# A change to a kernel

A Trainium2 kernel in raw Bass. Each change is traced through the code before it is run; then its result is given, and at the end why.

## The inputs

From the reference program:

~~~python
kernel_name = 'mk_conv_preact_d2_conv_nchw768_32eb48'
~~~

The reference program's inputs, by name, type and shape:

~~~text
x: float32 [2, 768, 64, 64]
L0_conv_in_proj_w: float32 [1536, 768]
L0_conv_conv_w: float32 [1536, 1, 3, 3]
L0_conv_conv_b: float32 [1536]
L0_conv_x_proj_w: float32 [56, 1536]
L0_conv_dt_w: float32 [1, 1536, 48]
L0_conv_dt_b: float32 [1, 1536]
L0_conv_A_log: float32 [1, 1536, 4]
L0_conv_D_param: float32 [1, 1536]
L0_conv_ln_g: float32 [1536]
L0_conv_ln_b: float32 [1536]
L0_conv_out_proj_w: float32 [768, 1536]
L1_conv_W_qkv: float32 [768, 768]
L1_conv_W_out: float32 [768, 768]
L1_conv_temp: float32 [12, 1]
~~~

## The kernel

This version passes the check below. Parts that the changes do not touch are left out, as marked.

~~~python
from contextlib import ExitStack
import concourse.bass as bass
from concourse import mybir
from concourse.alu_op_type import AluOpType as ALU
F32 = mybir.dt.float32
F32R = mybir.dt.float32r
ACT = mybir.ActivationFunctionType
AX = mybir.AxisListType
P = 128
EXPSET = "natural_log_exp_and_others"
SPSET = "softplus"
SILUSET = "silu_and_others"
def wait(eng, sem, value):
    if value > 0:
        eng.wait_ge(sem, value)
def mean_var(vec, v, nc, s, sums, squares, n, own, tmp, shift_scale, shift_bias):
    m, q, r, d = (tmp[:, i:i + 1] for i in range(8, 12))
    nc.vector.reduce_sum(m, sums, AX.X).then_inc(s, 1)
    nc.vector.reduce_sum(q, squares, AX.X).then_inc(s, 1)
    nc.vector.reciprocal(r, shift_scale).then_inc(s, 1)
    vec.wait_ge(s, v + 3)
    nc.vector.tensor_scalar(own[:, 0:1], m, 1.0 / n, None, ALU.mult).then_inc(s, 1)
    nc.vector.tensor_scalar(q, q, r, 1.0 / n, ALU.mult, ALU.mult).then_inc(s, 1)
    nc.vector.tensor_mul(d, shift_bias, r).then_inc(s, 1)
    vec.wait_ge(s, v + 6)
    nc.vector.tensor_mul(q, q, r).then_inc(s, 1)
    nc.vector.tensor_add(d, d, own[:, 0:1]).then_inc(s, 1)
    vec.wait_ge(s, v + 8)
    nc.vector.tensor_mul(d, d, d).then_inc(s, 1)
    vec.wait_ge(s, v + 9)
    nc.vector.tensor_sub(own[:, 1:2], q, d).then_inc(s, 1)
    vec.wait_ge(s, v + 10)
# ... lines 33 to 71 left out
        nc.scalar.activation(half, lg, ACT.Exp, scale=-0.5).then_inc(a, 1)
    return vector_steps, tensor_steps, scalar_steps
GN_V, GN_P, GN_A = 11, 2, 2
def build(nc, x, win, wout, xpw, dtw, cw, cols, alog, wqkv, wo2, temp, quad_d, pick_d, sel_d, selb_d,
          ident_d, out):
    B, C, H, W = x.shape
    T = H * W
    ROWS = 8
    N = ROWS * W
    CPB = H // ROWS
    NCH = B * CPB
    XT = C // P
    K = win.shape[0]
    NT = NCH * K
    R = dtw.shape[0]
    NS = 4
    PW = W + 2
    XTR = x.rearrange("b (p t) h w -> b p t (h w)", t=XT)
    OUTR = out.rearrange("b (p t) h w -> b p t (h w)", t=XT)
    x1_d = nc.dram_tensor("x1_scratch", [B, P, XT, T], F32).ap()
    woc_d = nc.dram_tensor("wout_scratch", [XT, P, K, P], F32).ap()
    bc_d = nc.dram_tensor("bc_scratch", [NCH, 2 * NS, N], F32).ap()
    q_d = nc.dram_tensor("q_scratch", [B, XT, CPB, P, N], F32).ap()
    with ExitStack() as keep:
        def sbk(name, shape):
            return keep.enter_context(nc.sbuf_tensor(name, shape, F32))
        quad = sbk("quad", [P, P])
        gsc = sbk("gsc", [P, 2 * B])
        gbi = sbk("gbi", [P, 2 * B])
        stats1 = sbk("stats1", [P, CPB * XT, 6])
# ... lines 102 to 112 stand in the diff
    (B, C, T, N, ROWS, W, CPB, NCH, XT, K, NT, R, NS, PW) = (
        g[n] for n in "B C T N ROWS W CPB NCH XT K NT R NS PW".split())
    XTR, x1_d, woc_d, bc_d = g["XTR"], g["x1_d"], g["woc_d"], g["bc_d"]
    quad, gsc, gbi, stats1, gtmp = g["quad"], g["gsc"], g["gbi"], g["stats1"], g["gtmp"]
    sum1, sq1 = g["sum1"], g["sq1"]
    DI = K * P
    with ExitStack() as ctx:
        def sb(name, shape):
            return ctx.enter_context(nc.sbuf_tensor(name, shape, F32))
# ... lines 122 to 134 left out
        H2 = C // 2
        NB = T // 512
# ... lines 137 to 160 stand in the diff
            return ctx.enter_context(nc.psum_tensor(name, shape, F32))
        p_in, p_cv, p_ln, p_op = (ps("p_" + n, [P, N]) for n in "in cv ln op".split())
        p_dt, p_da = ps("p_dt", [P, 2, N]), ps("p_da", [P, 2, N])
        p_sq, p_y = (p_ln[0:32, :], p_ln[32:64, :]), (p_ln[64:96, :], p_ln[96:P, :])
        def sem(name):
            return ctx.enter_context(nc.semaphore(name))
        s_win = [sem(f"s_win{n}") for n in range(NW)]
        s_wor = [sem(f"s_wor{n}") for n in range(NO)]
        s_xin, s_bw, s_b, s_c = sem("s_xin"), sem("s_bw"), sem("s_b"), [sem("s_c0"), sem("s_c1")]
        s_gv, s_gp, s_ga, s_st = sem("s_gv1"), sem("s_gp1"), sem("s_ga1"), sem("s_st1")
        s_xs = [sem(f"s_xst{n}") for n in range(4)]
        s_xrl = [sem(f"s_xrl{n}") for n in range(NX)]
        s_xrs = [sem(f"s_xrs{n}") for n in range(NX)]
# ... lines 174 to 181 left out
        L_CONV, S_SP, L_CH, L_SCAN, L_Y, L_SQ = 2, 15, 16, 17, 18, 19
        NSP = 4
        S_XP, S_LN, S_OP = (12, 13, 14), 31, 31
        S_OV = S_OP + 2
        CL = NCH - 1
        CE = CL - 1
        S_E = S_OP + K * CE
        HE = 2 * XT * CE
        OE = XT * CE
# ... lines 191 to 208 left out
        params = [(At[:], g["alog"]), (cwt[:], g["cw"]), (quad[:], g["quad_d"]), (fold[:], g["ident_d"]), (ident0[:], g["ident_d"]),
                  (swap[0:64, :], g["ident_d"][64:P, :]), (swap[64:P, :], g["ident_d"][0:64, :]),
                  (dtt[0:R, :].rearrange("r (j p) -> r j p", p=P), dtw2[0]),
                  (dtt[64:64 + R, :].rearrange("r (j p) -> r j p", p=P), dtw2[1])]
        PAR = 16 * (len(params) + 1)
        WIN = 16
# ... lines 215 to 230 stand in the diff
            if S_SP - 1 <= S <= S_SP:
                return [0] if S < S_SP else []
# ... lines 233 to 238 left out
        def chunk_at(S, rel):
            c, r = divmod(S - rel, K)
            return c if r == 0 and 0 <= c < NCH else None
# ... lines 242 to 263 left out
        def same_bank(i):
            return i - 2 if i <= 2 * K else i - 1
# ... lines 266 to 271 stand in the diff
            return max(i + 1 - K, 0)
        def zeros(i):
# ... lines 274 to 277 left out
        def cols_of(c):
            k = c % CPB
            lo = 0 if c == 0 else (ROWS * k + 1) * W
            hi = T if k == CPB - 1 else (ROWS * (k + 1) + 1) * W
            return lo, hi
        def joint(c):
            return c % CPB == CPB - 1 and c < CL
        def joints(c):
            return max(c, 0) // CPB if not joint(c) else c // CPB + 1
        def ucol(i):
            return UY[:, i % NU, :]
        TAPS = [(dy, dx) for dy in range(3) for dx in range(3) if (dy, dx) not in ((1, 1), (2, 1), (2, 2))]
# ... lines 290 to 314 left out
        with nc.Block() as block:
            @block.sync
            def _(sp):
# ... lines 318 to 351 left out
                for S in range(SLOTS):
# ... lines 353 to 410 left out
                    if S == NT + 2:
                        sp.wait_ge(s_tap, len(TAPS) * NT)
# ... lines 413 to 418 stand in the diff
                        sp.dma_start(x1_d[B - 1, :, m, T - 2 * N:T - N], x_e(m)).then_inc(s_xsl, 16)
                    if S == S_E:
                        sp.wait_ge(s_op, HE)
# ... lines 422 to 432 left out
            def _(pe):
# ... lines 434 to 450 left out
                def x_proj(c, q, S):
                    pe.wait_ge(s_silu, 3 * c + q + 1)
                    wait(pe, s_delta, K * c)
                    wait(pe, s_rstd, norms_before(S))
                    for k in range(4 * q, 4 * q + 4):
                        h = k % 2
                        last = nc.tensor.matmul(p_dt[64 * h:64 * h + 64, 0, :], xpt[:, k, :], ucol(c * K + k),
                                                start=(k < 2), stop=(k >= K - 2))
                        if k >= K - 2:
                            last.then_inc(s_xp, 1)
                def in_proj(i, fold_of, pair_of, S):
# ... lines 462 to 469 stand in the diff
                    n = N if joint(c) else hi - lo - off
# ... lines 471 to 476 stand in the diff
                            delta_pair(pair_of, S)
                        last = nc.tensor.matmul(bank_in(i)[:, 0:n], WR[:, i % NW, t, :], XN[:, t, off:off + n],
# ... lines 479 to 566 left out
                for S in range(SLOTS):
# ... lines 568 to 580 left out
                    if to_fold is not None and not inside:
# ... lines 582 to 590 stand in the diff
                        delta_pair(pairs[0], S)
                    c, m, h = half_at(S)
                    if c is not None and S % K == 0:
                        out_proj(c, m, range(h * HALF, (h + 1) * HALF))
# ... lines 595 to 633 left out
                    if c is not None:
                        pe.wait_ge(s_nt, 4 * (c + 1))
                        for tb in range(N // P):
                            last = nc.tensor.matmul(norm_bank(c)[:, 1, tb * P:(tb + 1) * P],
                                                    rst[:, tb:tb + 1].broadcast_to([P, P]), ident0[:],
                                                    start=True, stop=True)
# ... lines 640 to 645 stand in the diff
                            x_proj(c, q, S)
                    if new is not None and S % K == 0:
# ... lines 648 to 653 stand in the diff
            def _(act):
                nc.scalar.preload_act_table_set(EXPSET)
                act.wait_ge(s_zero, 1)
# ... lines 657 to 669 left out
                nc.scalar.activation(MEANS, p_da[:, :, 0:H2], ACT.Copy).then_inc(s_lv, 1)
                for k in range(3, 8):
# ... lines 672 to 678 stand in the diff
                    if c < 2:
                        src = o
                        if c == 0:
                            act.wait_ge(s_xin, 16)
                        else:
# ... lines 684 to 690 stand in the diff
                            for k in range(8, K):
# ... lines 692 to 699 stand in the diff
                          .then_inc(s_xn, 1)
                def decay(i, n):
                    j = i % K
                    act.wait_ge(s_delta, i + 1)
                    wait(act, s_cm, NS * i + n - 1)
                    nc.scalar.activation(p_da[:, n % 2, :], DL[:, i % ND, :], ACT.Exp,
                                         scale=At[:, j * NS + n:j * NS + n + 1]).then_inc(s_da, 1)
# ... lines 707 to 727 left out
                def x_dbl(c):
                    act.wait_ge(s_xf, c + 1)
                    nc.scalar.activation(XD[:], p_dt[:, 1, :], ACT.Copy).then_inc(s_xd, 1)
# ... lines 731 to 739 left out
                def evacuate(i):
# ... lines 741 to 755 left out
                    if k < CPB - 1:
                        wait(act, s_hin, hins(i))
                        nc.scalar.activation(HA[:, j], rows(bank_in(i)[:, N - 2 * W:N]), ACT.Copy).then_inc(s_hout, 1)
# ... lines 759 to 764 stand in the diff
                    nc.scalar.activation(mean, p_op[:, 0:1], ACT.Copy).then_inc(s_ga, 1)
                    nc.scalar.activation(dev, p_op[:, 0:1], ACT.Identity, bias=own_m, scale=-1.0).then_inc(s_ga, 1)
                    act.wait_ge(s_ga, GN_A + 2)
                    nc.scalar.activation(gtmp[:, 7:8], dev, ACT.Square).then_inc(s_ga, 1)
                    act.wait_ge(s_ga, GN_A + 3)
                    nc.scalar.activation(dev, gtmp[:, 7:8], ACT.Identity, bias=own_v).then_inc(s_ga, 1)
                def norm1_scale():
                    mean, var, lg, half, t = (gtmp[:, n:n + 1] for n in range(3, 8))
                    scale, bias = gsc[:, 1:2], gbi[:, 1:2]
# ... lines 774 to 791 left out
                for S in range(SLOTS):
# ... lines 793 to 797 left out
                    if c is not None:
                        act.wait_ge(s_rsb, c + 1)
                        wait(act, s_oa, XT * c)
                        nc.scalar.activation(RS[:], norm_bank(c)[:, 1, :], ACT.Copy).then_inc(s_rstd, 1)
# ... lines 802 to 807 stand in the diff
                        act.wait_ge(s_vev, b + 1)
                        wait(act, s_hin, hins(b))
                        wait(act, s_zero, zeros(b))
                        wait(act, s_rowev, first_rows(b))
                        wait(act, s_tap, len(TAPS) * b)
# ... lines 813 to 830 stand in the diff
                        nc.scalar.activation(ucol(i), ucol(i), ACT.Copy, scale=Dp[:, i % K:i % K + 1])\
# ... lines 832 to 839 stand in the diff
                    if i is not None:
                        keep_state(i, 0)
                        act.wait_ge(s_scp, 2 * i + 1)
                        decay(i, 2)
# ... lines 844 to 856 left out
                    if len(pairs) == 1 and (S % 4 == 1 or S < S_SP):
                        nc.scalar.preload_act_table_set(SPSET)
                        softplus(pairs[0])
# ... lines 860 to 865 stand in the diff
                    if S % 4 > 1:
                        r = None
                    if r is not None:
# ... lines 869 to 872 left out
                        nc.scalar.activation(JK[:], XR[:, r % NX, :], ACT.Square, bias=gbi[:, bb:bb + 1],
                                             scale=gsc[:, bb:bb + 1],
# ... lines 875 to 895 left out
                    if pairs:
# ... lines 897 to 911 stand in the diff
                    if new is not None and S % K == 0:
# ... lines 913 to 915 left out
                for r in range(XT * CL, XT * NCH):
                    act.wait_ge(s_ov, r + 1)
                    wait(act, s_bn, r)
# ... lines 919 to 924 stand in the diff
                pool.wait_ge(s_zero, 1)
                pool.wait_ge(s_set, SET_B)
                for k in range(K):
# ... lines 928 to 933 stand in the diff
                        gi = G[:, y % NG]
# ... lines 935 to 958 stand in the diff
                    if y is not None:
                        pool.wait_ge(s_ns2, y + 1)
                        pool.wait_ge(s_skip, y + 1)
                        nc.gpsimd.tensor_tensor(ucol(y), ucol(y), gi[:, 0], ALU.add).then_inc(s_y, 1)
# ... lines 963 to 970 left out
            def _(vec):
# ... lines 972 to 1008 left out
                def residual_add(r):
                    m = r % XT
                    vec.wait_ge(s_oa, r + 1)
                    vec.wait_ge(s_xrl[r % NX], 16 * (r // NX + 1))
                    bb, k = divmod(r // XT, CPB)
# ... lines 1014 to 1019 stand in the diff
                    else:
                        vec.wait_ge(s_op, HE + 2 * (m - 2) + 2)
                    vec.wait_ge(s_rstd, CL)
                    nc.vector.tensor_tensor(bank_e(m), bank_e(m), RS[:], ALU.mult).then_inc(s_oa, 1)
# ... lines 1024 to 1053 left out
                for S in range(SLOTS):
# ... lines 1055 to 1088 left out
                    if a is not None:
                        scan(a, 2)
# ... lines 1091 to 1096 stand in the diff
                        nc.vector.tensor_tensor(tst[:, 3, :], tcol(c, 4), tst[:, 2, :], ALU.mult).then_inc(s_nt, 1)
                        vec.wait_ge(s_nt, 4 * c + 1)
                        nc.vector.tensor_tensor(tcol(c, 5), tcol(c, 4), tst[:, 3, :], ALU.mult).then_inc(s_nt, 1)
# ... lines 1100 to 1115 left out
                def add_last(r):
                    m = r % XT
                    n = m * CPB + CPB - 1
                    vec.wait_ge(s_oa, r + 1)
# ... lines 1120 to 1125 stand in the diff
def layer1(nc, g):
    (B, C, T, N, CPB, XT) = (g[n] for n in "B C T N CPB XT".split())
    x1_d, q_d, OUTR = g["x1_d"], g["q_d"], g["OUTR"]
    quad, gsc, gbi, gtmp = g["quad"], g["gsc"], g["gbi"], g["gtmp"]
    sum1, sq1 = g["sum1"], g["sq1"]
    NH = 12
    TB = N // P
    NXH, NSQ, NJ, NRX, NXS = 10, 4, 3, 4, 3
    UC = B * CPB
    UNITS = 2 * UC
# ... lines 1136 to 1144 stand in the diff
        LT = sb("logits_t", [P, N])
        PT = sb("pi_t", [P, N], F32R)
        selb = sb("selb", [P, C], F32R)
        n2 = sb("n2", [P, B, XT, CPB])
# ... lines 1149 to 1152 left out
        lsel = sb("lsel", [P, XT, 32])
        fsel = sb("fsel", [P, NH])
        ident = sb("ident", [P, P])
        mx = sb("mx", [P, 4, TB])
# ... lines 1157 to 1163 stand in the diff
        p_pb, p_lt, p_pt = banks[:, 3:5, :], banks[:, 5, :], banks[:, 6, :]
# ... lines 1165 to 1180 stand in the diff
            return group_norm_scale(nc.vector, nc.tensor, nc.scalar, nc, (s_gv, s_gp, s_ga),
                                    None, CPB * XT, gtmp, p_sm, quad[:], 1e-5,
                                    gsc[:, B + b:B + b + 1], gbi[:, B + b:B + b + 1])
        def f32(ap):
            return ap.bitcast(F32)
        def hi(h):
            return XH[:, h % NXH, 0, :]
# ... lines 1188 to 1194 stand in the diff
            return divmod(u % UC, CPB)
        def soft(u):
# ... lines 1197 to 1201 left out
        def wait_used(eng, h):
            if h >= 0:
                u, q = divmod(h, XT)
                if q == XT - 1:
                    eng.wait_ge(s_acc, XT * (u + 1))
                else:
                    eng.wait_ge(s_mm, (XT - 1) * u + q + 1)
# ... lines 1209 to 1217 stand in the diff
                    if m >= 2:
                        sp.wait_ge(s_oh, m - 1)
                        sp.wait_ge(s_ol, m - 1)
                    sp.dma_start(WR[:, m % 2], g["wo2"][:, :, m * P:(m + 1) * P]).then_inc(s_wor[m % 2], 16)
                def load_tile(u, q):
                    if u >= UNITS:
                        return
                    h = XT * u + q
                    b, k = bk(u)
                    if is_c(u):
                        wait_used(sp, h - NXH)
                        n = h - XT * UC
                        sp.wait_ge(s_qs[n % NJ], 16 * (n // NJ + 1))
                        src = q_d[b, q, k]
                    else:
                        wait(sp, s_lo, h - NXS + 1)
                        src = x1_d[b, :, q, k * N:(k + 1) * N]
                    sp.dma_start(raw(h), src).then_inc(s_xl[h % NXH], 16)
                def load_x1(u, m):
# ... lines 1237 to 1242 left out
                    elif r < NXS:
                        sp.wait_ge(s_ol, XT)
# ... lines 1245 to 1255 stand in the diff
                for n in range(4):
                    sp.dma_start(fsel[32 * n:32 * n + NH, :], g["ident_d"][0:NH, 0:NH]).then_inc(s_par, 16)
                sp.dma_start(tmpc[:], g["temp"]).then_inc(s_par, 16)
                sp.dma_start(sel[:], g["sel_d"]).then_inc(s_par, 16)
# ... lines 1260 to 1321 left out
            def _(pe):
# ... lines 1323 to 1415 left out
                def products(u, ms):
                    for q in range(XT):
                        h = XT * u + q
                        for m in ms:
# ... lines 1420 to 1429 left out
                            last = nc.tensor.matmul(bank(m), WX[:, m, q, 1, :], hi(h), start=False,
                                                    stop=(q == XT - 1))
                            if q == XT - 1:
                                last.then_inc(s_acc, 1)
# ... lines 1434 to 1440 stand in the diff
                    for m in range(4):
# ... lines 1442 to 1444 left out
                    else:
                        products(u, (4,))
# ... lines 1447 to 1455 stand in the diff
                    nc.scalar.activation(WX[:, m, :, 0, :], WR[:, m % 2], ACT.Copy).then_inc(s_oh, 1)
                def prepare(u, q):
                    if u >= UNITS:
                        return
                    h = XT * u + q
                    b, k = bk(u)
                    act.wait_ge(s_xl[h % NXH], 16 * (h // NXH + 1))
                    if is_c(u):
                        act.wait_ge(s_fin, NF * (b + 1))
                        nc.scalar.activation(hi(h), raw(h), ACT.Copy,
                                             scale=small[:, b, 5, q:q + 1]).then_inc(s_hi, 1)
                    else:
                        act.wait_ge(s_gv, GN_V * (b + 1))
                        nc.scalar.activation(raw(h), raw(h), ACT.Identity, bias=gbi[:, B + b:B + b + 1],
                                             scale=gsc[:, B + b:B + b + 1]).then_inc(s_xn, 1)
                        act.wait_ge(s_xn, h + 1)
                        wait_used(act, h - NXH)
                        nc.scalar.activation(hi(h), raw(h), ACT.Copy).then_inc(s_hi, 1)
# ... lines 1474 to 1496 left out
                def pi_out(cc):
                    act.wait_ge(s_tp, cc + 1)
                    wait(act, s_pb, XT * cc)
                    nc.scalar.activation(PT[0:64, :], p_pt[0:64, :], ACT.Copy).then_inc(s_pt, 1)
                    act.wait_ge(s_pt, cc + 1)
# ... lines 1502 to 1513 stand in the diff
                    k = u % CPB
# ... lines 1515 to 1584 left out
                    else:
# ... lines 1586 to 1592 left out
                        if u == UC - 1:
                            for t in range(4):
                                square(CPB, t)
                        for q in range(XT):
# ... lines 1597 to 1606 stand in the diff
                                         f32(WX[:, m, :, 0, :])).then_inc(s_ol, 1)
                def rest(u, q):
                    if u >= UNITS:
                        return
                    h = XT * u + q
                    b, k = bk(u)
                    vec.wait_ge(s_hi, h + 1)
                    if is_c(u):
                        nc.vector.scalar_tensor_tensor(lo(h), raw(h), small[:, b, 5, q:q + 1], f32(hi(h)),
                                                       ALU.mult, ALU.subtract).then_inc(s_lo, 1)
                    else:
                        nc.vector.tensor_sub(lo(h), raw(h), f32(hi(h))).then_inc(s_lo, 1)
# ... lines 1619 to 1702 left out
                def norm(b):
# ... lines 1704 to 1715 stand in the diff
                    cc = soft(u)
# ... lines 1717 to 1797 left out
def kernel(**inputs):
# ... lines 1799 to 1802 left out
    C, DI = 768, 1536
    XT, K = C // P, DI // P
# ... lines 1805 to 1837 left out
~~~

## The check

Each version is built for the chip and then run in the instruction-level simulator with its race detector on. The run must end, and the outputs must be finite and agree with the reference within bounds. A version can fail by a data race, a semaphore race, a deadlock, NaN or inf, wrong values, a read of memory that it has not written, or a refusal by the build. The simulator fills memory that was never written with NaN and refuses most reads of bytes that still belong to an earlier tile. The race detector takes semaphore waits and drains, with what follows from them, as order. Queue order serves between TensorE's matmuls and transposes, except in the row-tile case below; on another engine it does not order a compute instruction's write after an earlier compute instruction's read, whatever the distance. It also counts as data races, when nothing orders them, two engines on one PSUM bank and 32-partition quadrant, reads included; two matmuls from different row tiles of one tiling mode into one bank and quadrant; and two Pool instructions in which different Q7 cores both read or both write the same 16 partitions, the cores being counted from each operand's start partition. A wait on an engine's compute instruction covers its earlier compute instructions. Most reads of SBUF or PSUM bytes last written under another tensor's name are refused, padding included.

## Change 1, to the kernel above

~~~diff
--- before.py
+++ after.py
@@ -102,11 +102,27 @@
         sum1 = sbk("sum1", [P, B, CPB * XT])
         sq1 = sbk("sq1", [P, B, CPB * XT])
         gtmp = sbk("gtmp", [P, 12])
+        both_u = sbk("both_u", [P, XT * T])
+        with nc.sbuf_tensor("rings_e", [P, 2 * XT * C], F32) as both_e:
+            pass
+        w_split = keep.enter_context(nc.sbuf_tensor("w_split", [P, 2 * XT * C], F32R))
+        with nc.sbuf_tensor("rings_f", [P, 20 * N], F32) as both_f:
+            pass
+        x_split = keep.enter_context(nc.sbuf_tensor("x_split", [P, 20 * N], F32R))
+        first = {n: keep.enter_context(nc.semaphore("t_" + n)) for n in "gv gp ga mv wh wl xn hi lo".split()}
+        first["wq"] = [keep.enter_context(nc.semaphore(f"t_wq{m}")) for m in range(XT)]
+        first["xl"] = [keep.enter_context(nc.semaphore(f"t_xl{n}")) for n in range(10)]
+        def x_first(q):
+            return both_u[:, (8 + q) * N:(9 + q) * N]
+        def w_first(m):
+            lo = 14 * N + C * m if m < 4 else 6 * N if m == 4 else 38 * N
+            return both_u[:, lo:lo + C].rearrange("p (t q) -> p t q", q=P)
         shared = dict(B=B, C=C, T=T, N=N, ROWS=ROWS, W=W, CPB=CPB, NCH=NCH, XT=XT, K=K, NT=NT, R=R, NS=NS, PW=PW,
                       XTR=XTR, OUTR=OUTR, x1_d=x1_d, woc_d=woc_d, bc_d=bc_d, q_d=q_d, quad=quad, gsc=gsc, gbi=gbi,
                       stats1=stats1, sum1=sum1, sq1=sq1, gtmp=gtmp, win=win, wout=wout, xpw=xpw, dtw=dtw, cw=cw, cols=cols,
                       alog=alog, wqkv=wqkv, wo2=wo2, temp=temp, quad_d=quad_d, pick_d=pick_d, sel_d=sel_d,
-                      selb_d=selb_d, ident_d=ident_d)
+                      selb_d=selb_d, ident_d=ident_d, both_u=both_u, both_e=both_e, both_f=both_f, w_split=w_split, x_split=x_split, first=first,
+                      x_first=x_first, w_first=w_first)
         layer0(nc, shared)
         layer1(nc, shared)
 def layer0(nc, g):
@@ -137,24 +153,28 @@
         NW, NO, NV, NX, NG, ND = 2, 2, 3, 2, 3, 5
         NU = 3 * K + 4
         HALF = K // 2
+        UU, EE, FF = g["both_u"], g["both_e"], g["both_f"]
+        first, x_first, w_first = g["first"], g["x_first"], g["w_first"]
+        WX = g["w_split"].rearrange("p (m t h q) -> p m t h q", m=XT, t=XT, h=2)
+        XH = g["x_split"].rearrange("p (s h n) -> p s h n", h=2, n=N)
         WV = sb("win_v", [P, NW * XT * P + NV * (ROWS + 2) * PW])
         WR = WV[:, 0:NW * XT * P].rearrange("p (s t q) -> p s t q", s=NW, t=XT)
-        OR = sb("wout_ring", [P, NO, HALF, P])
+        OR = FF[:, 16 * N:16 * N + NO * HALF * P].rearrange("p (s k q) -> p s k q", s=NO, k=HALF)
         VS = WV[:, NW * XT * P:].rearrange("p (s r w) -> p s r w", s=NV, r=ROWS + 2)
         HA = sb("halo", [P, K, 2, W])
-        UY = sb("uy", [P, NU, N])
-        BC = sb("bc", [P, 2 * NS, N])
+        UY = UU[:, 0:NU * N].rearrange("p (s n) -> p s n", n=N)
+        BC = FF[:, 0:2 * NS * N].rearrange("p (s n) -> p s n", n=N)
         BB, CB = BC[:, 0:NS, :], BC[:, NS:2 * NS, :]
-        XN = sb("xn", [P, XT, N + W])
-        XR = sb("x_res", [P, NX, N])
-        G = sb("g_ring", [P, NG, NS, N])
-        DL = sb("delta", [P, ND, N])
-        DU = sb("du", [P, N])
-        SQ = sb("sq", [P, 2, N])
-        LS = sb("ln_sums", [P, N])
-        CT = sb("conv_part", [P, 2, N])
-        RS = sb("ln_rstd", [P, N])
-        XD = sb("x_dbl", [P, N])
+        XN = UU[:, NU * N:NU * N + XT * (N + W)].rearrange("p (t n) -> p t n", t=XT)
+        XR = FF[:, 10 * N:12 * N].rearrange("p (s n) -> p s n", s=NX)
+        G = EE[:, 0:NG * NS * N].rearrange("p (g s n) -> p g s n", g=NG, s=NS)
+        DL = EE[:, 12 * N:17 * N].rearrange("p (s n) -> p s n", n=N)
+        DU = EE[:, 17 * N:18 * N]
+        SQ = FF[:, 12 * N:14 * N].rearrange("p (s n) -> p s n", n=N)
+        LS = UU[:, 47 * N:48 * N]
+        CT = FF[:, 8 * N:10 * N].rearrange("p (s n) -> p s n", s=2)
+        RS = FF[:, 14 * N:15 * N]
+        XD = FF[:, 15 * N:16 * N]
         JK = ctx.enter_context(nc.sbuf_tensor("sq_out", [P, N], mybir.dt.bfloat16))
         ST = sb("state", [P, K, NS])
         def ps(name, shape):
@@ -215,16 +235,17 @@
         WST = WIN + 16 * K
         SET_X, SET_L, SET_F, SET_B = 1, 8, 9, 10
         PM = 2
-        NX0 = 2 * (XT - 1)
+        def scaled(c):
+            return XT * min(c + 1, 2) + XT // 2 * max(c - 1, 0) + joints(c)
         WOA = XN[:].rearrange("p t n -> p (t n)")[:, 0:2 * K * P].rearrange("p (m k q) -> p m k q", m=2, k=K)
         WOB = WV[:, 0:2 * K * P].rearrange("p (m k q) -> p m k q", m=2, k=K)
         def tile(S, lag):
             i = S - lag
             return i if 0 <= i < NT else None
         def conv_at(S):
-            return tile(S, L_CONV - 1) if S < K + 3 else tile(S, L_CONV) if S > K + 3 else None
+            return tile(S, L_CONV - 1) if S < K + 4 else tile(S, L_CONV) if S > K + 4 else None
         def x_dbl_at(S):
-            return 0 if S == K + 1 else chunk_at(S, S_XP[2] + 1) if S > S_XP[2] + 1 else None
+            return 0 if S == K + 2 else chunk_at(S, S_XP[2] + 1) if S > S_XP[2] + 1 else None
         PAIRS = {0: (0,), 2: (2,), 4: (4,), 6: (6,), 8: (8, 10)}
         def pairs_at(S):
             c, r = divmod(S - S_SP, K)
@@ -266,6 +287,9 @@
         norm0_vector, norm0_tensor, norm0_scalar = group_norm_scale(
             nc.vector, nc.tensor, nc.scalar, nc, (s_gv, s_gp, s_ga), stats1[:], CPB * XT, gtmp, p_op, quad[:],
             1e-5, gsc[:, 0:1], gbi[:, 0:1])
+        norm_x1_vector, norm_x1_tensor, norm_x1_scalar = group_norm_scale(
+            nc.vector, nc.tensor, nc.scalar, nc, (first["gv"], first["gp"], first["ga"]), None, CPB * XT, gtmp,
+            p_da[:, 0, 64:66], quad[:], 1e-5, gsc[:, B:B + 1], gbi[:, B:B + 1])
         def houts(i):
             return max(min(i + 1, NT - K), 0)
         def hins(i):
@@ -413,6 +437,13 @@
                         sp.wait_ge(s_ct, 2 * NT)
                         for m in range(2):
                             sp.dma_start(WOB[:, m], woc_d[2 + m]).then_inc(s_wol, 16)
+                    if S == S_E + 8:
+                        sp.wait_ge(s_op, HE + 8)
+                        for n in range(NX):
+                            sp.wait_ge(s_xrs[n], 16 * (CPB * XT // NX))
+                        for q in range(XT):
+                            sp.dma_start(w_first(q), g["wqkv"][:, :, q * P:(q + 1) * P]).then_inc(first["wq"][q], 16)
+                            sp.dma_start(x_first(q), x1_d[0, :, q, 0:N]).then_inc(first["xl"][q], 16)
                     n, m = out_e(S, 2)
                     if n is not None:
                         sp.wait_ge(s_ov, OE + n + 1)
@@ -462,8 +493,8 @@
                     c, j = divmod(i, K)
                     lo, hi = cols_of(c)
                     pe.wait_ge(s_win[i % NW], 16 * (i // NW + 1))
-                    if i > K:
-                        pe.wait_ge(s_xn, NX0 + c + 1 + joints(c))
+                    if joint(c) or c > 0 and j > 0:
+                        pe.wait_ge(s_xn, scaled(c))
                     wait(pe, s_vev, same_bank(i) + 1)
                     wait(pe, s_hout, houts(same_bank(i)))
                     off = W if c == 0 else 0
@@ -471,6 +502,8 @@
                     for t in range(XT):
                         if i == K:
                             pe.wait_ge(s_xn, XT + t + 1)
+                        if c > 1 and j == 0 and t % 2 == 0 and not joint(c):
+                            pe.wait_ge(s_xn, scaled(c - 1) + t // 2 + 1)
                         if t == 1 and fold_of is not None:
                             fold_xproj(fold_of)
                         if t == 3 and pair_of is not None:
@@ -582,9 +615,6 @@
                         fold_xproj(to_fold)
                     if len(pairs) == 1 and not inside:
                         delta_pair(pairs[0], S)
-                    if S == K + 1:
-                        x_proj(0, 1, S)
-                        x_proj(0, 2, S)
                     if new is not None and S % K:
                         in_proj(new, to_fold, pairs[0] if inside and pairs else None, S)
                     if len(pairs) > 1:
@@ -640,6 +670,15 @@
                         last.then_inc(s_rsb, 1)
                     for ms, k0, k1 in LAST.get(S, ()):
                         last_products(ms, range(k0, k1))
+                        if S == S_E + 10 and ms[0] == 0:
+                            pe.wait_ge(s_cm, NS * NT)
+                            pe.wait_ge(first["gv"], 1)
+                            nc.tensor.matmul(p_da[:, 0, 64:65], quad[:], gtmp[:, 0:1], start=True, stop=True)\
+                              .then_inc(first["gp"], 1)
+                        if S == S_E + 10 and ms[0] == 1:
+                            pe.wait_ge(first["gv"], 5)
+                            nc.tensor.matmul(p_da[:, 0, 65:66], quad[:], gtmp[:, 2:3], start=True, stop=True)\
+                              .then_inc(first["gp"], 1)
                     for q in range(3):
                         c = chunk_at(S, S_XP[q])
                         if c is not None and (c, q) not in ((0, 1), (0, 2)):
@@ -648,6 +687,9 @@
                         if not within:
                             first_row(new)
                         in_proj(new, None, None, S)
+                    if S == K + 1:
+                        x_proj(0, 1, S)
+                        x_proj(0, 2, S)
                     if new is not None and not within and (S + 1) % K:
                         first_row(new + 1)
             @block.scalar
@@ -672,7 +714,7 @@
                     scale_wout(k)
                 norm0_scalar(0, 0, 0)
                 act.wait_ge(s_gv, GN_V)
-                def load_norm(c):
+                def load_norm(c, ts=range(6)):
                     lo, hi = cols_of(c)
                     b = c // CPB
                     o = XN[:, :, 0:hi - lo]
@@ -684,7 +726,7 @@
                             act.wait_ge(s_xsl, 32)
                             act.wait_ge(s_inp, K)
                             src = XRAW[:, 0:XT, 0:hi - lo]
-                        for t in range(XT):
+                        for t in ts:
                             nc.scalar.activation(o[:, t], src[:, t], ACT.Identity, bias=gbi[:, 0:1], scale=gsc[:, 0:1])\
                               .then_inc(s_xn, 1)
                         if c == 0:
@@ -692,8 +734,9 @@
                                 scale_wout(k)
                         return
                     act.wait_ge(s_xin, 16 * (c + joints(c)))
-                    nc.scalar.activation(o, o, ACT.Identity, bias=gbi[:, b:b + 1], scale=gsc[:, b:b + 1])\
-                      .then_inc(s_xn, 1)
+                    for t in range(0, XT, 2):
+                        nc.scalar.activation(o[:, t:t + 2], o[:, t:t + 2], ACT.Identity, bias=gbi[:, b:b + 1],
+                                             scale=gsc[:, b:b + 1]).then_inc(s_xn, 1)
                     if joint(c):
                         o = XN[:, :, N - W:N]
                         nc.scalar.activation(o, o, ACT.Identity, bias=gbi[:, b + 1:b + 2], scale=gsc[:, b + 1:b + 2])\
@@ -759,6 +802,25 @@
                     elif c < CL:
                         wait(act, s_hin, hins(i))
                         nc.scalar.activation(HA[:, j, 1], bank_in(i)[:, N - W:N], ACT.Copy).then_inc(s_hout, 1)
+                def split_wqkv(m):
+                    act.wait_ge(first["wq"][m], 16)
+                    nc.scalar.activation(WX[:, m, :, 0, :], w_first(m), ACT.Copy).then_inc(first["wh"], 1)
+                def prepare(q):
+                    act.wait_ge(first["xl"][q], 16)
+                    act.wait_ge(first["gv"], GN_V)
+                    nc.scalar.activation(x_first(q), x_first(q), ACT.Identity, bias=gbi[:, B:B + 1],
+                                         scale=gsc[:, B:B + 1]).then_inc(first["xn"], 1)
+                    act.wait_ge(first["xn"], q + 1)
+                    if q < 2:
+                        act.wait_ge(s_dbu, NT)
+                    elif q < 4:
+                        act.wait_ge(s_cm, NS * NT)
+                    elif q == 4:
+                        act.wait_ge(s_conv, 2 * NT)
+                    else:
+                        for n in range(NX):
+                            act.wait_ge(s_xrs[n], 16 * (OE // NX))
+                    nc.scalar.activation(XH[:, q, 0, :], x_first(q), ACT.Copy).then_inc(first["hi"], 1)
                 def norm1_shift():
                     own_m, own_v, dev, mean = gtmp[:, 0:1], gtmp[:, 1:2], gtmp[:, 2:3], gtmp[:, 3:4]
                     act.wait_ge(s_gp, GN_P + 1)
@@ -802,6 +864,8 @@
                     new = tile(S, 0)
                     if new is not None and S % K and new < K:
                         row_out(new)
+                    if S == K:
+                        load_norm(1, range(4))
                     b = conv_at(S)
                     if b is not None:
                         j = b % K
@@ -813,18 +877,23 @@
                         nc.scalar.activation(rows(p_cv[:]), win_view(b, 1, 1), ACT.Identity,
                                              bias=convb[:, j:j + 1], scale=cwt[:, j, 4:5]).then_inc(s_tap0, 1)
                     if S == K:
-                        load_norm(1)
+                        load_norm(1, range(4, XT))
                     if S == K + 1:
                         nc.scalar.preload_act_table_set(SILUSET)
                         silu(2)
+                    if S == K + 2:
                         x_dbl_sums(0)
                     i = tile(S, L_SQ)
+                    if i == NT - 1:
+                        norm_x1_scalar(0, 0, 0)
                     if i is not None:
                         act.wait_ge(s_y, i + 1)
                         wait(act, s_ln, 2 * (i // 2))
                         nc.scalar.activation(SQ[:, i % 2], ucol(i), ACT.Square).then_inc(s_sq, 1)
                     if b is not None:
                         product(b, 0)
+                    if S == K + 2:
+                        x_dbl(0)
                     i = tile(S, L_SCAN)
                     if i is not None:
                         act.wait_ge(s_du, i + 1)
@@ -832,8 +901,6 @@
                           .then_inc(s_skip, 1)
                     if b is not None:
                         product(b, 1)
-                    if S == K + 1:
-                        x_dbl(0)
                     c = chunk_at(S, S_XP[2] + 1)
                     if c is not None and c > 0:
                         x_dbl_sums(c)
@@ -860,6 +927,9 @@
                         softplus(pairs[0] + 1)
                         nc.scalar.preload_act_table_set(EXPSET)
                         pairs = []
+                    if S == L_CH:
+                        decay(0, 0)
+                        decay(0, 1)
                     if new is not None and S % K and S % 4 in (0, 1):
                         evacuate(new)
                     r = out_at(S, S_OV if S % 4 == 1 else S_OV + 1)
@@ -897,15 +967,25 @@
                         nc.scalar.preload_act_table_set(EXPSET)
                     if new is not None and S % 4 == 3 and len(pairs) < 2:
                         evacuate(new)
+                    if S == S_E + 11:
+                        act.wait_ge(s_y, NT)
+                        act.wait_ge(s_dbu, NT)
+                        for m in range(XT):
+                            split_wqkv(m)
+                    if S == S_E + 13:
+                        prepare(3)
                     c = chunk_at(S, S_LN - 1)
                     if c is not None:
                         act.wait_ge(s_ln, K * (c + 1))
                         nc.scalar.activation(LS[:], p_ln[:], ACT.Copy).then_inc(s_ls, 1)
+                    if S == S_E + 12:
+                        for q in range(3):
+                            prepare(q)
                     i = tile(S, L_SCAN)
                     if i is not None:
                         keep_state(i, 1)
                     i = tile(S, L_CH)
-                    if i is not None:
+                    if i is not None and i > 0:
                         wait(act, s_scp, 2 * i)
                         decay(i, 0)
                         decay(i, 1)
@@ -919,6 +999,8 @@
                     n = (r % XT) * CPB + CPB - 1
                     nc.scalar.activation(JK[:], last_x(r % XT), ACT.Square, bias=gbi[:, B - 1:B],
                                          scale=gsc[:, B - 1:B], accum_out=sq1[:, B - 1, n:n + 1]).then_inc(s_bn, 1)
+                    if r % XT in (0, 1):
+                        prepare(4 + r % XT)
             @block.gpsimd
             def _(pool):
                 nc.gpsimd.memset(VS, 0.0).then_inc(s_zero, 1)
@@ -928,6 +1010,23 @@
                     o = WT[:, k, :].rearrange("p (h m) -> p h m", h=2)
                     pool.wait_ge(s_lv, 7 if k < 3 else k + 5)
                     nc.gpsimd.tensor_tensor(o, o, MEANS, ALU.subtract).then_inc(s_set, 1)
+                def additions(b):
+                    pool.wait_ge(s_ct, 2 * b + 1)
+                    pool.wait_ge(s_tap, len(TAPS) * (b + 1))
+                    nc.gpsimd.tensor_tensor(ucol(b), ucol(b), CT[:, 0], ALU.add).then_inc(s_conv, 1)
+                    pool.wait_ge(s_ct, 2 * b + 2)
+                    pool.wait_ge(s_conv, 2 * b + 1)
+                    nc.gpsimd.tensor_tensor(ucol(b), ucol(b), CT[:, 1], ALU.add).then_inc(s_conv, 1)
+                def input_product(i):
+                    pool.wait_ge(s_delta, i + 1)
+                    wait(pool, s_dbu, i)
+                    nc.gpsimd.tensor_tensor(DU[:], DL[:, i % ND, :], ucol(i), ALU.mult).then_inc(s_du, 1)
+                    c = i // K
+                    pool.wait_ge(s_du, i + 1)
+                    wait(pool, s_y, i - NG + 1)
+                    pool.wait_ge(s_b, 16 * (c + 1))
+                    nc.gpsimd.tensor_tensor(G[:, i % NG], DU[:].unsqueeze(1).broadcast_to([P, NS, N]),
+                                            BB[:], ALU.mult).then_inc(s_dbu, 1)
                 for S in range(SLOTS):
                     y, i = tile(S, L_Y), tile(S, L_CH)
                     if y is not None:
@@ -935,24 +1034,12 @@
                         pool.wait_ge(s_cm, NS * (y + 1))
                         nc.gpsimd.dma_start(gi[:, 0:2], gi[:, 2:4], accum_op=ALU.add).then_inc(s_ns1[y % NG], 16)
                     b = conv_at(S - 1)
+                    if i is not None and S == L_CH:
+                        input_product(i)
                     if b is not None:
-                        pool.wait_ge(s_ct, 2 * b + 1)
-                        pool.wait_ge(s_tap, len(TAPS) * (b + 1))
-                        nc.gpsimd.tensor_tensor(ucol(b), ucol(b), CT[:, 0], ALU.add).then_inc(s_conv, 1)
-                        pool.wait_ge(s_ct, 2 * b + 2)
-                        pool.wait_ge(s_conv, 2 * b + 1)
-                        nc.gpsimd.tensor_tensor(ucol(b), ucol(b), CT[:, 1], ALU.add).then_inc(s_conv, 1)
-                    if i is not None:
-                        pool.wait_ge(s_delta, i + 1)
-                        wait(pool, s_dbu, i)
-                        nc.gpsimd.tensor_tensor(DU[:], DL[:, i % ND, :], ucol(i), ALU.mult).then_inc(s_du, 1)
-                    if i is not None:
-                        c = i // K
-                        pool.wait_ge(s_du, i + 1)
-                        wait(pool, s_y, i - NG + 1)
-                        pool.wait_ge(s_b, 16 * (c + 1))
-                        nc.gpsimd.tensor_tensor(G[:, i % NG], DU[:].unsqueeze(1).broadcast_to([P, NS, N]),
-                                                BB[:], ALU.mult).then_inc(s_dbu, 1)
+                        additions(b)
+                    if i is not None and S > L_CH:
+                        input_product(i)
                     if y is not None:
                         pool.wait_ge(s_ns1[y % NG], 16 * (y // NG + 1))
                         nc.gpsimd.tensor_tensor(gi[:, 0], gi[:, 0], gi[:, 1], ALU.add).then_inc(s_ns2, 1)
@@ -1014,6 +1101,13 @@
                     nc.vector.scalar_tensor_tensor(XR[:, r % NX, :], p_op[:], bm[:, m:m + 1], XR[:, r % NX, :],
                                                    ALU.add, ALU.add,
                                                    accum_out=sum1[:, bb, m * CPB + k:m * CPB + k + 1]).then_inc(s_ov, 1)
+                def rest_wqkv(m):
+                    vec.wait_ge(first["wh"], m + 1)
+                    nc.vector.tensor_sub(WX[:, m, :, 1, :], w_first(m), WX[:, m, :, 0, :].bitcast(F32))\
+                      .then_inc(first["wl"], 1)
+                def rest(q):
+                    vec.wait_ge(first["hi"], q + 1)
+                    nc.vector.tensor_sub(XH[:, q, 1, :], x_first(q), XH[:, q, 0, :].bitcast(F32)).then_inc(first["lo"], 1)
                 def scale_e(n, m):
                     if m < 2:
                         vec.wait_ge(s_ope, m + 1)
@@ -1091,6 +1185,17 @@
                         scan(a, 3)
                         times_c(a, 2)
                         times_c(a, 3)
+                    if S == S_E + 10:
+                        vec.wait_ge(s_bn, CPB * XT)
+                        mean_var(vec, 0, nc, first["mv"], sum1[:, 0], sq1[:, 0], XT * T, gtmp[:, 0:2], gtmp,
+                                 gsc[:, 0:1], gbi[:, 0:1])
+                        norm_x1_vector(0, 0, 0)
+                        for m in range(XT):
+                            rest_wqkv(m)
+                        rest(0)
+                        rest(1)
+                    if S == S_E + 13:
+                        rest(2)
                     c = chunk_at(S, S_LN + 1)
                     if c is not None:
                         vec.wait_ge(s_rs0, c + 1)
@@ -1120,6 +1225,7 @@
                     vec.wait_ge(s_xll, PAR + 16 * XT)
                     nc.vector.scalar_tensor_tensor(last_x(m), last_bank(m), bm[:, m:m + 1], last_x(m), ALU.add, ALU.add,
                                                    accum_out=sum1[:, B - 1, n:n + 1]).then_inc(s_ov, 1)
+                rest(3)
                 for r in range(XT * CL, XT * NCH):
                     scale_last(r)
                     add_last(r)
@@ -1136,9 +1242,9 @@
     with ExitStack() as ctx:
         def sb(name, shape, dtype=F32):
             return ctx.enter_context(nc.sbuf_tensor(name, shape, dtype))
-        WX = sb("w_split", [P, XT, XT, 2, P], F32R)
-        XH = sb("x_split", [P, NXH, 2, N], F32R)
-        WW = sb("w_all", [P, XT, T])
+        WX = g["w_split"].rearrange("p (m t h q) -> p m t h q", m=XT, t=XT, h=2)
+        XH = g["x_split"].rearrange("p (s h n) -> p s h n", h=2, n=N)
+        WW = g["both_u"].rearrange("p (t n) -> p t n", t=XT)
         SQ = sb("w_sq", [P, NSQ, N])
         JK = sb("q_ring", [P, NJ, N])
         RX = sb("x1_ring", [P, NRX, N])
@@ -1157,7 +1263,6 @@
         lz = sb("lz", [P, TB, NH])
         pi = sb("pi", [P, TB, 64])
         sh = sb("sh", [NH, B, CPB + 1])
-        WRAW = WW[:, :, T - C:T]
         WR = RX[:].rearrange("p s n -> p (s n)")[:, 0:2 * C].rearrange("p (s q o) -> p s q o", s=2, q=XT)
         SB0 = SQ[:].rearrange("p s n -> p (s n)")[:, 0:C]
         banks = ctx.enter_context(nc.psum_tensor("banks", [P, 8, N], F32))
@@ -1165,16 +1270,17 @@
         p_lg, p_sh, p_sm = banks[:, 7, 0:TB * NH], banks[:, 7, 64:64 + XT], banks[:, 7, 128:130]
         def sem(name):
             return ctx.enter_context(nc.semaphore(name))
-        s_wq = [sem(f"t_wq{m}") for m in range(XT)]
+        first, x_first = g["first"], g["x_first"]
         s_wor = [sem(f"t_wor{n}") for n in range(2)]
-        s_xl = [sem(f"t_xl{n}") for n in range(NXH)]
+        s_xl = first["xl"]
         s_qs = [sem(f"t_qs{n}") for n in range(NJ)]
         s_rx = [sem(f"t_rx{n}") for n in range(NRX)]
         s_os = [sem(f"t_os{n}") for n in range(NRX)]
-        (s_par, s_gv, s_gp, s_ga, s_mv, s_zero, s_wh, s_wl, s_oh, s_ol, s_xn, s_hi, s_lo, s_mm, s_acc, s_ev,
+        s_gv, s_gp, s_ga, s_mv, s_wl, s_xn, s_hi, s_lo = (first[n] for n in "gv gp ga mv wl xn hi lo".split())
+        (s_par, s_zero, s_oh, s_ol, s_mm, s_acc, s_ev,
          s_ss, s_n2, s_lsel, s_w2, s_lgp, s_lt, s_tl, s_mx, s_lz, s_ez, s_pi, s_tp, s_pt, s_sum, s_pl, s_pb,
          s_q, s_dn, s_sh, s_sp, s_fin, s_sel) = (sem("t_" + n) for n in (
-             "par gv gp ga mv zero wh wl oh ol xn hi lo mm acc ev ss n2 lsel w2 lgp lt tl mx lz ez pi tp pt sum "
+             "par zero oh ol mm acc ev ss n2 lsel w2 lgp lt tl mx lz ez pi tp pt sum "
              "pl pb q dn sh sp fin sel").split())
         NM, NN, NF = 3, 4, 6
         def steps(b):
@@ -1188,7 +1294,7 @@
         def lo(h):
             return XH[:, h % NXH, 1, :]
         def raw(h):
-            return RX[:, h % NXS, :] if h < XT * UC else f32(lo(h))
+            return x_first(h) if h < XT else RX[:, h % NXS, :] if h < XT * UC else f32(lo(h))
         def is_c(u):
             return u >= UC
         def bk(u):
@@ -1209,9 +1315,6 @@
         with nc.Block() as block:
             @block.sync
             def _(sp):
-                def load_wqkv(m):
-                    sp.dma_start(WRAW[:, :, m * P:(m + 1) * P], g["wqkv"][:, :, m * P:(m + 1) * P])\
-                      .then_inc(s_wq[m], 16)
                 def load_wo(m):
                     if m == 0:
                         sp.wait_ge(s_lo, XT * UC)
@@ -1245,11 +1348,6 @@
                     else:
                         sp.wait_ge(s_ss, XT * UC)
                     sp.dma_start(RX[:, r % NRX, :], x1_d[b, :, m, k * N:(k + 1) * N]).then_inc(s_rx[r % NRX], 16)
-                load_wqkv(0)
-                for q in range(XT):
-                    load_tile(0, q)
-                for m in range(1, XT):
-                    load_wqkv(m)
                 sp.wait_ge(s_zero, 4)
                 sp.dma_start(SB0[0:NH], g["selb_d"]).then_inc(s_par, 16)
                 sp.dma_start(SB0[32:32 + NH], g["selb_d"]).then_inc(s_par, 16)
@@ -1434,7 +1532,6 @@
                         if ms[-1] == XT - 1 and q < XT - 1:
                             last.then_inc(s_mm, 1)
                         between(u, ms[0], q)
-                steps(0)[1](0, 0, 0)
                 for u in range(UNITS):
                     if u == CPB:
                         pe.wait_ge(s_par, 16 * 9)
@@ -1447,9 +1544,6 @@
                         products(u, (5,))
             @block.scalar
             def _(act):
-                def split_wqkv(m):
-                    act.wait_ge(s_wq[m], 16)
-                    nc.scalar.activation(WX[:, m, :, 0, :], WRAW[:, :, m * P:(m + 1) * P], ACT.Copy).then_inc(s_wh, 1)
                 def split_wo(m):
                     act.wait_ge(s_wor[m % 2], 16 * (m // 2 + 1))
                     act.wait_ge(s_acc, XT * (UC - 1) + m + 1)
@@ -1502,12 +1596,6 @@
                     nc.scalar.activation(p_pt[0:NH, :], p_pt[0:NH, :], ACT.Copy,
                                          accum_out=sh[:, cc // CPB, cc % CPB:cc % CPB + 1]).then_inc(s_sum, 1)
                 nc.scalar.preload_act_table_set(EXPSET)
-                split_wqkv(0)
-                steps(0)[2](0, 0, 0)
-                for q in range(XT):
-                    prepare(0, q)
-                for m in range(1, XT):
-                    split_wqkv(m)
                 for u in range(UNITS):
                     cc = soft(u)
                     nxt = u + 1
@@ -1597,10 +1685,6 @@
                             prepare(nxt, q)
             @block.vector
             def _(vec):
-                def rest_wqkv(m):
-                    vec.wait_ge(s_wh, m + 1)
-                    nc.vector.tensor_sub(WX[:, m, :, 1, :], WRAW[:, :, m * P:(m + 1) * P],
-                                         f32(WX[:, m, :, 0, :])).then_inc(s_wl, 1)
                 def rest_wo(m):
                     vec.wait_ge(s_oh, m + 1)
                     nc.vector.tensor_sub(WX[:, m, :, 1, :], WR[:, m % 2],
@@ -1704,12 +1788,8 @@
                     mean_var(vec, MV * b, nc, s_mv, sum1[:, b], sq1[:, b], XT * T, gtmp[:, 0:2], gtmp,
                              gsc[:, b:b + 1], gbi[:, b:b + 1])
                     steps(b)[0](GN_V * b, GN_P * b, GN_A * b)
-                norm(0)
-                rest_wqkv(0)
-                for q in range(XT):
-                    rest(0, q)
-                for m in range(1, XT):
-                    rest_wqkv(m)
+                rest(0, 4)
+                rest(0, 5)
                 for u in range(UNITS):
                     if u == CPB:
                         vec.wait_ge(s_par, 16 * 9)
~~~

### Trace

**1. The diff, hunk by hunk.**
- `build`: adds `both_u`, `rings_e` then `w_split`, `rings_f` then `x_split`, the `first` semaphores, and `x_first`/`w_first`.
- layer0 allocations: UY, XN, LS become views of `both_u`; G, DL, DU of `both_e`; BC, CT, XR, SQ, RS, XD, OR of `both_f`.
- `scaled(c)` replaces `NX0`; `conv_at` and `x_dbl_at` shift one slot; `norm_x1_*` works on `p_da[:, 0, 64:66]`.
- SP: early loads of wqkv and six x1 tiles at `S_E + 8`.
- PE: new `s_xn` waits, two norm matmuls in slot `S_E + 10`, `x_proj(0, 1)` and `(0, 2)` moved to the slot's end.
- ScalarE: `load_norm` split by `ts`, `split_wqkv`, `prepare`, first decays moved up.
- Pool: `additions` and `input_product` become functions; their order is reversed only at `L_CH`.
- VectorE: first-image norm, `rest_wqkv`, `rest` inside layer0.
- layer1: the three big tensors and nine counters inherited; its start-up removed.

**2. Sizes.** The 48-slot use of `both_u` (LS ends at 48N) matches XT·T only if T = 8N, so CPB = 8, H = 64. Taking W = 64 gives N = 512, C = 1.5N. UY has NU = 40 slots, 0..40N. XN takes 6·576 = 3456 elements, 6.75N, ending at 46.75N, below LS at 47N. `rings_e` has 9216 = 18N: G 12N, DL to 17N, DU to 18N. `rings_f`: BC 8N, CT to 10N, XR to 12N, SQ to 14N, RS to 15N, XD to 16N, OR 1536 = 3N to 19N of 20N. All views fit without overlap. The moved rings were 169.5 KiB and the shared blocks hold 172; the remaining tensors are partly unseen, so no total can be formed.

**3. Names.** Could a read meet bytes written under another name? layer0 reads the rings through `both_e`/`both_f` and writes `w_split`/`x_split` before either is read. The residuals read only the halves `WX[..., 0, :]` and `XH[:, q, 0, :]` that ScalarE has just written. `w_first`, `x_first` and `WW` all carry the name `both_u`. The alias rests on the freed space being handed out again at the same size, which the closed `with` blocks arrange.

**4. `s_xn` counts.** Chunks 0 and 1 add six each, later chunks three, a joint one more. With B = 2, chunk 7 is the joint: scaled(7) = 12 + 18 + 1 = 31. Tile 96 (c = 8, j = 0) then waits 32, 33, 34 at t = 0, 2, 4, exactly its three activations; j > 0 waits scaled(8) = 34. Chunk 1's first tile waits 7..12. For c = 7 the first activations cover hi - lo = 7W columns and the joint one N-W:N, disjoint. The counts agree.

**5. Start-up slots.** `conv_at`: S = 15 gives 14, S = 16 none, S = 17 gives 15, so no tile is lost or doubled. In slot 13 PE's moved `x_proj` needs `silu(2)`, whose last tile 11 is finished by Pool in slot 13 from taps of slot 12. `x_dbl_sums(0)` and `x_dbl(0)` follow in ScalarE's slot 14, before the first softplus. Is there a cycle with PE's fold? The printed scalar waits before the sums need taps of tiles 0..12 only, done in slot 13. Pool's slot 16 asks `s_delta >= 1`, made in slot 14. `decay(0, 0)` and `(0, 1)` are skipped later by `i > 0`, so each occurs once.

**6. Early loads.** With NCH = 16, CE = 14 and S_E = 199. Chunk 14 holds tiles 168..179, UY slots 8..19; chunk 15 holds 180..191, slots 20..31. `x_first` takes 8..13, `w_first` 14..19, 6..7.5 and 38..39.5, the last two from chunk 13. Are chunk 14's product reads over? `scale_e` shows m = 2..5 reaching `HE + 2 * (m - 2) + 2`, so `HE + 8` is its last product counted there; m < 2 is counted by `s_ope`, whose place is left out. x1 of image 0 has 48 stores, 24 per ring, and `16 * (CPB * XT // NX)` = 384 waits for them.

**7. Overwriting rings.** WX m = 0..3 covers G, m = 4, 5 cover DL and DU. ScalarE's own decay reads of DL need more than queue order: `act.wait_ge(s_y, NT)` follows products that need the scans of those decays. `s_dbu >= NT` releases DU. XH slots 0, 1 lie on BB, guarded by `s_dbu`; 2, 3 on CB by `s_cm`; 4 on CT by `s_conv`; 5 on XR by 672 per ring. ScalarE's earlier squares of XR finish before the tail's `wait(act, s_bn, r)` at 90 and 91. In each slot the low half follows `first["hi"]`.

**8. The early norm.** VectorE enters it in slot 209 after `s_bn >= 48`. PE's matmuls wait `s_cm >= NS * NT`, met by the last scans around slot 208, so `p_da` is no longer being scanned. ScalarE supplies its part in slot 210, ahead of `s_y`. VectorE then waits for `wh` (ScalarE slot 210) and `hi` 1 and 2 (slot 211). Could ScalarE meanwhile need VectorE? The printed LayerNorm step at `S_LN + 1` for c = 15 falls at 212, and slot 210's LS copy needs only PE. Where chunk 14's remaining residual adds and squares stand is left out, so no cycle is shown.

**9. The norm's bank.** `start=True` clears written bits over the bank and quadrants, as the Trainium skill's PSUM page states. A pending accumulation in `p_da[:, 0]` would lose its sum. The mapping of `last_bank` and `norm_bank` is left out; no printed accumulation is open there. The broadcast of chunk 15's norm waits `s_nt`, which VectorE issues after this norm.

**10. layer1.** Among the removed waits: `s_wq`, `s_wh`, image 0's norm. `s_xn`, `s_hi`, `xl`, `gv`, `gp`, `ga` continue from layer0's totals. `s_lo` stands at 4 and `rest(0, 4)`, `rest(0, 5)` bring it to 6, with `raw(h)` giving `x_first(h)`. Unit 0 stores WW at slots 0, 8, 16 and so on; the wqkv residuals and tiles 0..3 are consumed in layer0's block. Slots 12 and 13 belong to later units 4 and 5.

**11. Weighing.** The riskiest new access is ScalarE's write of WX over G and DL; `act.wait_ge(s_y, NT)` with `act.wait_ge(s_dbu, NT)` closes it. What stays open is VectorE's long stay in slot 209 and the bank of the early norm, both resting on left-out lines. No fault follows from the printed ones, so a pass is the forecast, with deadlock as the chief alternative.

Verdict before the run: it passes the check (chance of passing: 64 in 100).

### Result

The version failed with a data race.

~~~text
PsumBankConflict: PSUM bank conflict (core 0): PE WRITE(p_da) and the earlier Activation READ(p_da) both use PSUM bank 6, partitions 0-31, and nothing orders them: the earlier instruction is Activation instruction #3182 and engine PE is only synchronized with Activation instructions through #3181.
Prior Instruction I-16316 : ACT Activation wait:S[q_cm]>=768 out=[dt.float32@state_set+46:[[48, 128], [1, 2]]] in=[dt.float32@p_da_set+511:[[1024, 128], [512, 2]], 0, 1, 0] func=ActivationFunctionType.Copy  update:S[q_scp]++1
Current Instruction I-6761 :  PE Matmult wait:S[t_gv]>=1 out=[dt.float32@p_da_set+64:[[1024, 128], [1, 1]]] in=[dt.float32@gtmp_set:[[12, 128], [1, 1]], dt.float32@quad_set:[[128, 128], [1, 128]]] start_tensor_calc=True stop_tensor_calc=True tile_size=(128, 128) tile_position=(0, 0)  update:S[t_gp]++1
~~~

## Trying a fix

The message sets PE's matmul into `p_da` column 64, waiting `t_gv` >= 1, against ScalarE's #3182; PE is synchronized only through #3181. #3182 waits `q_cm` >= 768, reads columns 511 of both `p_da` halves, writes state offset 46 = 11·4 + 2 and raises `q_scp`: it is `keep_state(NT - 1, 1)`. PE's own `s_cm` wait, NS·NT = 768, is the event that releases this copy, so copy and matmul may run together. The added `S_E + 10` matmul set this off; step 8 considered only the scans. PE must wait for the copy itself. The `s_scp` waits before `decay(i, 2)` and `decay(i, 0)` give 2i + 1 and 2i + 2 after the two copies, hence 2·NT = 384 finally. The first matmul is the place: the second follows it in PE's queue.

~~~diff
--- before.py
+++ after.py
@@ -673,4 +673,5 @@
                         if S == S_E + 10 and ms[0] == 0:
                             pe.wait_ge(s_cm, NS * NT)
+                            pe.wait_ge(s_scp, 2 * NT)
                             pe.wait_ge(first["gv"], 1)
                             nc.tensor.matmul(p_da[:, 0, 64:65], quad[:], gtmp[:, 0:1], start=True, stop=True)\
~~~

`s_scp` reaches 384 only when the named copy is complete, so ScalarE's last state read precedes the PE write. That copy stands in ScalarE's slot 208, PE's wait in slot 209, and the copy needs only the `times_c` products that VectorE issues before its norm; no cycle appears there. The remaining risk is a second fault that this one hid: a cycle through VectorE's long stay in slot 209, or another user of the bank in a left-out line. Chance of passing: 71 in 100.

The patched version passed the check.

The pass confirms that PE's wait for `s_scp` at 384 removes the conflict and closes no cycle; no chip ran it. It cures the fault, giving up only PE's overlap with that copy; the `s_cm` wait beside it is now implied. The cause's "2i + 2" is inferred: `wait(act, s_scp, 2 * i)` names the count left by the preceding tile. That the copy is `keep_state(NT - 1, 1)` is only likely, its body being left out.

## Why change 1 failed

The check counts two engines on one PSUM bank and 32-partition quadrant as a conflict when nothing orders them, reads included, so the distance between the columns does not help.

The Trainium skill's PSUM page says simultaneous TensorE-write and ScalarE-read on one bank × quadrant raise `PSUM_COLLISION` even at disjoint columns, so on a chip an overlap can end in that error and wrong data. VectorE's norm steps come before `gv`, but they do not wait for the copy to finish; no chip ran either version.

Before the change this norm ran in `layer1`'s own block, on `p_sm`, apart from `layer0`'s copies out of `p_da`.

The trace in hindsight. Step 8 went wrong: "PE's matmuls wait `s_cm >= NS * NT`, met by the last scans around slot 208, so `p_da` is no longer being scanned." Its numbers hold, but it took the scanning engine for the only reader of `p_da`, and never listed ScalarE's `keep_state`.

The printed code points to that reader. `act.wait_ge(s_scp, 2 * i + 1)` stands between `keep_state(i, 0)` and `decay(i, 2)`, and `wait(act, s_scp, 2 * i)` before `decay(i, 0)`. Since `decay` overwrites `p_da[:, n % 2, :]` and already waits `s_cm`, the extra `s_scp` waits mark another access to `p_da` to be finished. PE's new matmul had no such wait.

Step 9 asked only about open accumulations in the bank, not about another engine's access. Step 11 did leave the bank of the early norm open, but ranked the wrong access riskiest and named deadlock as the chief alternative; the patched version passed with the access that it ranked riskiest and VectorE's long stay unchanged.

To carry over. When a change gives a PSUM bank a new access, list every access of the other engines to the same bank and 32-partition quadrants, reads included and whatever the columns. For each earlier one, find an order that follows from its completion: a wait on it, on a later compute instruction or a drain of its engine, or on something that itself waited for it. A semaphore that releases the reader does not show that it has finished.
